# A change to a kernel

A Trainium2 kernel in raw Bass. Each change is traced through the code before it is run; then its result is given, and at the end why.

## The inputs

From the reference program:

~~~python
kernel_name = 'mk_hybrid_d2_jaxref_r8_174a96'
~~~

The reference program's inputs, by name, type and shape:

~~~text
L0_attn_a_x: float32 [2, 1024, 128]
L0_attn_a_Wq: float32 [1024, 128]
L0_attn_a_Wk: float32 [256, 128]
L0_attn_a_Wv: float32 [256, 128]
L0_attn_a_Wo: float32 [128, 1024]
L0_attn_a_qA: float32 [8, 128]
L0_attn_a_qB: float32 [1024, 8]
L0_attn_a_kA: float32 [8, 128]
L0_attn_a_kB: float32 [256, 8]
L0_attn_a_vA: float32 [8, 128]
L0_attn_a_vB: float32 [256, 8]
L0_attn_a_oA: float32 [8, 1024]
L0_attn_a_oB: float32 [128, 8]
L0_attn_b_Wq: float32 [128, 128]
L0_attn_b_bq: float32 [128]
L0_attn_b_Wk: float32 [128, 128]
L0_attn_b_bk: float32 [128]
L0_attn_b_Wv: float32 [128, 128]
L0_attn_b_bv: float32 [128]
L0_attn_b_Wo: float32 [128, 128]
L0_attn_b_bo: float32 [128]
L0_ffn_gate_query: float32 [16, 128]
L0_ffn_log_temp: float32 []
L0_ffn_w1: float32 [16, 128, 512]
L0_ffn_b1: float32 [16, 512]
L0_ffn_w2: float32 [16, 512, 128]
L0_ffn_b2: float32 [16, 128]
L1_attn_a_Wq: float32 [128, 128]
L1_attn_a_Wk: float32 [128, 128]
L1_attn_a_Wv: float32 [128, 128]
L1_attn_a_Wo: float32 [128, 128]
L1_attn_b_time_decay: float32 [128]
L1_attn_b_time_first: float32 [128]
L1_attn_b_time_mix_k: float32 [1, 1, 128]
L1_attn_b_time_mix_v: float32 [1, 1, 128]
L1_attn_b_time_mix_r: float32 [1, 1, 128]
L1_attn_b_W_key: float32 [128, 128]
L1_attn_b_W_value: float32 [128, 128]
L1_attn_b_W_receptance: float32 [128, 128]
L1_attn_b_W_output: float32 [128, 128]
L1_ffn_ln1_w: float32 [128]
L1_ffn_c_attn_w: float32 [128, 384]
L1_ffn_c_proj_w: float32 [128, 128]
L1_ffn_ln2_w: float32 [128]
L1_ffn_router_w: float32 [128, 8]
L1_ffn_w1: float32 [128, 2048]
L1_ffn_w2: float32 [2048, 128]
~~~

## The kernel

This version passes the check below. Parts that the changes do not touch are left out, as marked.

~~~python
from contextlib import ExitStack, contextmanager
import concourse.bass as bass
from concourse import mybir
import numpy as np
F32 = mybir.dt.float32
U32 = mybir.dt.uint32
BF16 = mybir.dt.bfloat16
F32R = mybir.dt.float32r
ALU = mybir.AluOpType
ACT = mybir.ActivationFunctionType
AX = mybir.AxisListType.X
P = 128
B, T = 2, 1024
NT = T // P
TT = B * NT
N = B * T
HALF = 512
# ... lines 18 to 26 left out
E1, F1, TOPK = 8, 256, 2
class Stage:
# ... lines 29 to 32 left out
    def sb(self, name, shape, dt=F32):
        self.names[name] = self.names.get(name, 0) + 1
        if self.names[name] > 1:
            name = f"{name}_{self.names[name]}"
        return self.ctx.enter_context(self.nc.sbuf_tensor(name, shape, dt))
@contextmanager
def phase(S, n_sems):
    sems = S.pool[:n_sems]
    with S.nc.Block() as block:
        yield block, sems
    nums = [s.num for s in sems]
    S.nc.multi_engine_barrier(list(S.nc.engines), sems_to_clear=range(min(nums), max(nums) + 1))
# ... lines 45 to 56 left out
def load(S, pairs):
    with phase(S, 1) as (block, (landed,)):
        @block.sync
        def _(sp):
            for dst, src in pairs:
                sp.dma_start(dst, src).then_inc(landed, 16)
            sp.wait_ge(landed, 16 * len(pairs))
def layer_norm(S, src, wcol=None):
    with phase(S, 6) as (block, (dve_done, var_ready, std_ready, xn_ready, tp_ready, tp_read)):
        @block.vector
        def _(dve):
            ch = Chain(dve, dve_done)
            for t in range(TT):
                ch.mark(dve.bn_stats(S.stats[:, t, :], src[:, t, :]))
            ch.wait()
            for t in range(TT):
                ch.mark(dve.bn_aggr(S.mv[:, t, :], S.stats[:, t, :]))
            ch.wait()
            dve.tensor_scalar(S.rstd[:], S.mv[:, :, 1], 1e-5, None, ALU.add).then_inc(var_ready, 1)
            dve.wait_ge(std_ready, 1)
            ch.link(dve.reciprocal(S.rstd[:], S.rstd[:]))
            for t in range(TT):
                dve.tensor_scalar(S.XN[:, t, :], src[:, t, :], S.mv[:, t, 0:1], S.rstd[:, t:t + 1],
                                  ALU.subtract, ALU.mult).then_inc(xn_ready, 1)
        @block.tensor
        def _(pe):
            for g in range(TT // 4):
                pe.wait_ge(xn_ready, 4 * g + 4)
                if g >= 2:
                    pe.wait_ge(tp_read, g - 1)
                for k in range(4):
                    t = pe.transpose(S.PS[:, g % 2, k * P:(k + 1) * P], S.XN[:, 4 * g + k, :], S.ident[:])
                t.then_inc(tp_ready, 1)
        @block.scalar
        def _(act):
            act.wait_ge(var_ready, 1)
            act.activation(S.rstd[:], S.rstd[:], ACT.Sqrt).then_inc(std_ready, 1)
            for g in range(TT // 4):
                act.wait_ge(tp_ready, g + 1)
                act.activation(S.XTf[:, g * HALF:(g + 1) * HALF], S.PS[:, g % 2, :], ACT.Copy,
                               scale=1.0 if wcol is None else wcol).then_inc(tp_read, 1)
# ... lines 98 to 101 left out
def products(S, units):
    on_dve = [u.add_scale is not None or (n % 2 == 0 and u.func is None) for n, u in enumerate(units)]
    before = [sum(on_dve[:n + 1]) for n in range(len(units))]
    def used(u):
        return max(sl.stop for sl, _ in u.chains)
    with phase(S, 3) as (block, (bank_ready, dve_read, act_read)):
        @block.tensor
        def _(pe):
            for n, u in enumerate(units):
                if n >= 4:
                    if on_dve[n - 4]:
                        pe.wait_ge(dve_read, before[n - 4])
                    else:
                        pe.wait_ge(act_read, n - 3 - before[n - 4])
                for sl, chain in u.chains:
                    for i, (lhsT, rhs) in enumerate(chain):
                        m = pe.matmul(S.PS[0:u.rows, n % 4, sl], lhsT, rhs, start=i == 0, stop=i == len(chain) - 1)
                m.then_inc(bank_ready, 1)
        @block.vector
        def _(dve):
            for n, u in enumerate(units):
                if not on_dve[n]:
                    continue
                dve.wait_ge(bank_ready, n + 1)
                bank = S.PS[0:u.rows, n % 4, 0:used(u)]
                if u.add_scale is not None:
                    dve.scalar_tensor_tensor(u.dst, bank, u.add_scale, u.dst, ALU.mult, ALU.add).then_inc(dve_read, 1)
                elif u.scale is not None:
                    dve.tensor_scalar(u.dst, bank, u.scale, None, ALU.mult).then_inc(dve_read, 1)
                elif u.bias is not None:
                    dve.tensor_scalar(u.dst, bank, u.bias, None, ALU.add).then_inc(dve_read, 1)
                else:
                    dve.tensor_copy(u.dst, bank).then_inc(dve_read, 1)
        @block.scalar
        def _(act):
            for n, u in enumerate(units):
                if on_dve[n]:
                    continue
                act.wait_ge(bank_ready, n + 1)
                bank = S.PS[0:u.rows, n % 4, 0:used(u)]
                act.activation(u.dst, bank, u.func or (ACT.Identity if u.bias is not None else ACT.Copy),
                               bias=u.bias if u.bias is not None else 0.0,
                               scale=u.scale if u.scale is not None else 1.0).then_inc(act_read, 1)
def channel_units(S, w, dst, src=None, bias=None, func=None, scale=None):
    src = S.XTf if src is None else src
    return [Unit([(slice(0, HALF), [(w, src[:, n * HALF:(n + 1) * HALF])])], dst[:, n * HALF:(n + 1) * HALF],
                 bias=bias, func=func, scale=scale) for n in range(N // HALF)]
def token_units(S, w, dst, src=None, bias_row=None, add_scale=None):
    src = S.XTf if src is None else src
# ... lines 151 to 168 left out
def row_groups(nk):
    if nk(NT - 1) == 1:
        return [(0, 1, 2, 3), (4, 5, 6, 7)]
    return [(j,) for pair in zip(range(NT - 1, 3, -1), range(4)) for j in pair]
# ... lines 173 to 198 left out
def attention(S, F, nh, nk, tri, use_max):
    units, groups = units_of(nk), row_groups(nk)
    nu, nr, lead, PS = len(units), len(groups), use_max, S.PS
    at = schedule(nh, nk, lead, F.group, F.row_sums, F.after)
    BUFS, BUFP = 4, S.Pt.shape[1]
    with phase(S, 26) as (block, sems):
# ... lines 205 to 220 left out
        def lo_part(eng, U, c0, done):
# ... lines 222 to 226 left out
            eng.tensor_tensor(S.Pl[:, b, c0:HALF], S.Pt[:, b, c0:HALF], S.Ph[:, b, c0:HALF].bitcast(F32),
                              ALU.subtract).then_inc(done, 1)
# ... lines 229 to 231 left out
        def rows_bank(e, w):
            m = turn_of[e] % 2
            return PS[:, 2 * m:2 * m + 2, :].rearrange("p a c -> p (a c)")[:, 0:w]
# ... lines 235 to 237 left out
        def _(sp):
            def load_c(h):
                sp.wait_ge(c_copied, h + 1)
                if h >= BUFS:
                    sp.wait_ge(cols_ready, (h - BUFS + 1) * nu)
                    if F.row_sums:
                        sp.wait_ge(spread_done, 2 * (h - BUFS + 1))
                for i, rows in enumerate(F.c_rows(h)):
                    sp.dma_start(rows, S.ct[24 * i:24 * (i + 1), h % 2, :]).then_inc(c_loaded[h % BUFS], 16)
            def load_head(h):
                if not F.n_load:
                    return
                if h >= BUFS:
                    sp.wait_ge(cols_ready, (h - BUFS + 1) * nu)
                F.load(sp, h, loaded[h % BUFS])
# ... lines 253 to 278 left out
        def _(pe):
# ... lines 280 to 293 left out
            for events in at:
                for what, h, i in events:
# ... lines 296 to 315 left out
                    elif what == "cols":
# ... lines 317 to 330 left out
                        bank = PS[:, banks[U % len(banks)], :]
# ... lines 332 to 339 left out
                    elif what == "values_hi":
# ... lines 341 to 346 left out
                        start, out = h % F.group == 0 and kt == 0, PS[0:F.m, 6 + side, c0:HALF]
# ... lines 348 to 356 left out
                    elif what == "values_lo" and not whole(h * nu + i):
# ... lines 358 to 360 left out
                        pe.matmul(PS[0:F.m, 6 + side, c0:HALF], F.v_tile(h, kt), S.Pl[:, U % BUFP, c0:HALF],
# ... lines 362 to 413 left out
        def _(act):
            for events in at:
                for what, h, i in events:
                    if what == "cols":
# ... lines 418 to 422 left out
                        b, bank = U % BUFP, PS[:, banks[U % len(banks)], c0:HALF]
# ... lines 424 to 426 left out
                    elif what == "row_sum":
# ... lines 428 to 433 left out
                        act.activation(S.idle[:], rows_bank(("rows", h, i), T), ACT.Exp, bias=S.nmax[:, h % 2, j:j + 1],
# ... lines 435 to 437 left out
class NarrowHeads:
# ... lines 439 to 441 left out
        self.after = (3, 4, 1) if use_max else (4, 6, 1)
        self.whole_every, self.hi_every, self.lo_every = (0, 0, 3) if use_max else (0, 2, 2)
        self.S, self.parts, self.b, self.OT = S, parts, b, OT
    def load(self, sp, h, sem):
        qp, kp = self.parts
        for i in range(3):
            sp.dma_start(self.S.Qst[24 * i:24 * (i + 1), h % 4, :],
                         qp[h, i, :, self.b, :].unsqueeze(0).to_broadcast([3, HD8, T])).then_inc(sem, 16)
        sp.dma_start(self.S.Kst[0:72, h % 4, :],
                     kp[h, :, :, self.b, :].rearrange("j r t -> (j r) t").unsqueeze(0).to_broadcast([3, 24, T])).then_inc(sem, 16)
    def rows_mm(self, pe, h, j, out, c0, c1, stop):
        S = self.S
# ... lines 454 to 456 left out
        S = self.S
# ... lines 458 to 462 left out
        S, c = self.S, HD8 * (h % 4)
        to = S.Vm[:, h % 4, :, 0:64].rearrange("p t (i c) -> p t i c", i=2)[:, :, :, c:c + HD8]
# ... lines 465 to 467 left out
    def divide(self, dve, h, side, step, divided):
        S, g = self.S, h // 4
        n, cols, ch = 2 * g + side, slice(side * HALF, (side + 1) * HALF), slice(32 * g, 32 * (g + 1))
        bank = S.PS[:, 6 + side, :]
        dve.tensor_copy(S.Ou[ch, side, :], bank[32:64, :]).then_inc(step, 1)
        dve.tensor_copy(S.Rs[ch, side, :], bank[64:96, :]).then_inc(step, 1)
        done = 2 * n + (n == NH // 2 - 1)
        dve.wait_ge(step, done + 1)
        dve.tensor_tensor(S.Ou[ch, side, :], bank[0:32, :], S.Ou[ch, side, :], ALU.add).then_inc(divided, 1)
        if h == NH - 1:
            dve.wait_ge(step, done + 2)
            dve.reciprocal(S.Rs[:, side, :], S.Rs[:, side, :]).then_inc(step, 1)
            dve.wait_ge(step, done + 3)
            dve.wait_ge(divided, n + 1)
            dve.tensor_tensor(self.OT[:, self.b, cols], S.Ou[:, side, :], S.Rs[:, side, :], ALU.mult)
def split_heads(S, jobs, V):
    chunks = [(x, dst, b) for x, dst in jobs for b in range(B)]
    with phase(S, 5) as (block, (part_done, rest_done, stored, zeroed, v_hi)):
        @block.gpsimd
        def _(pool):
            for b in range(B):
                hi, lo = S.Vs[:, b, :, 0, :], S.Vs[:, b, :, 1, :]
                pool.tensor_copy(hi, V[:, b]).then_inc(v_hi, 1)
                pool.wait_ge(v_hi, b + 1)
                pool.tensor_tensor(lo, V[:, b], hi.bitcast(F32), ALU.subtract)
            for h in range(4):
                pool.tensor_copy(S.Vm[:, h, :, :], S.rowmask[:, h:h + 1, :].to_broadcast([P, NT, 96]))
        @block.scalar
        def _(act):
            for n, (x, dst, b) in enumerate(chunks):
                xb = split_b(x)[:, b, :]
                if n >= 2:
                    act.wait_ge(stored, 48 * (n - 1))
                for i in range(3):
                    if i:
                        act.wait_ge(rest_done, 2 * n + i)
                    act.activation(S.parts[:, n % 2, i, :], xb, ACT.Copy).then_inc(part_done, 1)
        @block.vector
        def _(dve):
            for n, (x, dst, b) in enumerate(chunks):
                xb = split_b(x)[:, b, :]
                for i in range(2):
                    dve.wait_ge(part_done, 3 * n + i + 1)
                    dve.tensor_tensor(xb, xb, S.parts[:, n % 2, i, :], ALU.subtract).then_inc(rest_done, 1)
                if n < 2:
                    dve.memset((S.Qst, S.Kst)[n][64:128, :, :], 0.0).then_inc(zeroed, 1)
            dve.wait_ge(zeroed, 2)
            dve.memset(S.Kst[96:99, :, :], 1.0)
        @block.sync
        def _(sp):
            for n, (x, dst, b) in enumerate(chunks):
                sp.wait_ge(part_done, 3 * n + 3)
                if n >= 1:
                    sp.wait_ge(stored, 48 * n)
                for i in range(3):
                    sp.dma_start(dst[:, i, :, b, :], S.parts[:, n % 2, i, :]).then_inc(stored, 16)
            sp.wait_ge(stored, 48 * len(chunks))
def narrow_attention(S, Q, K, V, OT, nk, tri, use_max):
    with ExitStack() as ctx:
        outer, S.ctx = S.ctx, ctx
        S.Qst, S.Kst = S.sb("q_stack", [P, 4, T], BF16), S.sb("k_stack", [P, 4, T], BF16)
        S.parts = S.sb("parts", [P, 2, 3, T], BF16)
        S.Vm = S.sb("v_masked", [P, 4, NT, 96], F32R)
        S.Rs, S.Ou = S.sb("sum_inv", [P, 2, HALF]), S.sb("o_sum", [P, 2, HALF])
        S.Pt, S.Ph, S.Pl = (S.sb(n, [P, 8, HALF], dt) for n, dt in (("probs", F32), ("probs_hi", F32R), ("probs_lo", F32R)))
        S.Vs = S.sb("v_split", [P, B, NT, 2, P], F32R)
        V = V.rearrange("p (b t c) -> p b t c", b=B, c=P)
        split_heads(S, [(Q, S.q_parts), (K, S.k_parts)], V)
        with S.nc.Fori(0, B) as b:
            F = NarrowHeads(S, (S.q_parts, S.k_parts), b, split_b(OT), use_max)
            attention(S, F, NH, nk, tri, use_max)
        S.ctx = outer
def split_b(t):
    return t.rearrange("p (b t) -> p b t", b=B)
class WideHeads:
# ... lines 543 to 545 left out
    after = 3, 4, 1
    def __init__(self, S, Kh, Kl, V, OT):
        self.S, self.Kh, self.Kl, self.V, self.OT = S, Kh, Kl, V, OT
# ... lines 549 to 558 left out
    def c_rows(self, h):
        return [self.S.crow[0:3, h % 4, :], self.S.irow[0:3, h % 4, :]]
    def prepare_v(self, pool, h, step):
        hi, lo, v = self.S.Vm[:, :, :, 0:HD], self.S.Vm[:, :, :, HD:P], self.V[:, :, :, 0:HD]
        pool.tensor_copy(hi, v).then_inc(step, 1)
        pool.wait_ge(step, 1)
        pool.tensor_tensor(lo, v, hi.bitcast(F32), ALU.subtract).then_inc(step, 1)
    def v_tile(self, h, kt):
        return self.S.Vm[:, h // REP, kt, :]
    def spread(self, pe, h, side, out):
        return pe.matmul(out, self.S.ones_b[:], self.S.irow[:, h % 4, side * HALF:(side + 1) * HALF], start=True, stop=True)
    def divide(self, dve, h, side, step, divided, inv):
        S, n, ch = self.S, 2 * h + side, slice(HD * (h % 2), HD * (h % 2 + 1))
        bank, o = S.PS[:, 6 + side, :], S.Ou[ch, side, :]
        dve.tensor_copy(o, bank[HD:P, :]).then_inc(step, 1)
        dve.wait_ge(step, 2 * n + 1)
        dve.tensor_tensor(o, bank[0:HD, :], o, ALU.add).then_inc(step, 1)
        dve.wait_ge(step, 2 * n + 2)
        dve.tensor_tensor(self.OT[ch, h // REP, h % REP // 2, side * HALF:(side + 1) * HALF], o, inv[ch, :], ALU.mult).then_inc(divided, 1)
def attention_l0a(S, D):
    with ExitStack() as ctx:
        outer, S.ctx = S.ctx, ctx
        V = S.sb("l0a_v", [P, B, NT, P])
        Kh, Kl = S.sb("l0a_kh", [P, B, T], F32R), S.sb("l0a_kl", [P, B, T], F32R)
        S.Qw = S.sb("l0a_qw", [P, B * REP, T], F32R)
        S.crow, S.irow = S.sb("l0a_crow", [P, 4, T], BF16), S.sb("l0a_irow", [P, 4, T], BF16)
        S.Vm, S.Ou = S.sb("l0a_vm", [P, B, NT, P], F32R), S.sb("l0a_ou", [P, 2, HALF])
        S.idle = S.sb("l0a_idle", [P, T], BF16)
        W = S.sb("l0a_w", [P, 896])
# ... lines 588 to 594 stand in the diff
                pool.memset(S.crow[:], 0.0)
                pool.memset(S.irow[:], 0.0)
        with S.nc.Fori(0, NKV) as g:
            load(S, [(W[:], D["l0a_w"][g]), (lb[:], D["l0a_lb"][g]), (wo[:], D["l0a_wo"][g]), (oa[:], D["l0a_oa"][g])])
            lora = [(slice(0, HALF), [(la[:, 0, :], lb[:, 0:512])], W[:, 0:512]),
                    (slice(0, 256), [(la[:, 1, :], lb[:, 512:768])], W[:, 512:768]),
                    (slice(0, 128), [(la[:, 2, :], lb[:, 768:896])], W[:, 768:896]),
                    (slice(0, 128), [(oa[:, 0:P], ob[:])], wo[:, 0, :]),
# ... lines 603 to 612 stand in the diff
                             for h in range(REP)]
                    jobs += [(b, W[:, 0:128], W[:, 128:256], HD ** -0.5, heads[0:2]),
                             (b, W[:, 256:384], W[:, 384:512], HD ** -0.5, heads[2:4]),
                             (b, W[:, 512:640], W[:, 640:768], 1.0, [(slice(0, P), Kh[:, b, :], Kl[:, b, :])])]
                rope_project(S, split_b(S.XTf), jobs, cosT, sinT, t_cos, t_sin, t_sum, t_hi)
            Vf, units = V.rearrange("p b t c -> p (b t) c"), []
            for t4 in range(TT // 4):
                chains = [(slice(k * P, (k + 1) * P), [(S.XTf[:, (4 * t4 + k) * P:(4 * t4 + k + 1) * P], W[:, 768:896])])
                          for k in range(4)]
                units.append(Unit(chains, Vf[:, 4 * t4:4 * t4 + 4, :].rearrange("p t c -> p (t c)")))
            products(S, units)
            with ExitStack() as S.ctx:
                S.Pt, S.Ph, S.Pl = (S.sb("l0a_" + n, [P, 6, HALF], dt) for n, dt in (("p", F32), ("ph", F32R), ("pl", F32R)))
                attention(S, WideHeads(S, Kh, Kl, V, OT), B * REP, lambda j: NT, None, True)
            units = []
            for t4 in range(TT // 4):
                b, tok = divmod(4 * t4, NT)
                chains = [(slice(k * P, (k + 1) * P),
                           [(OT[:, b, i, (tok + k) * P:(tok + k + 1) * P], wo[:, i, :]) for i in range(2)])
                          for k in range(4)]
                units.append(Unit(chains, S.X[:, 4 * t4:4 * t4 + 4, :].rearrange("p t c -> p (t c)"), add_scale=1.0))
            products(S, units)
        S.ctx = outer
def rope_project(S, x, jobs, cosT, sinT, t_cos, t_sin, t_sum, t_hi):
    units = [(job, n) for job in jobs for n in range(T // HALF)]
    with phase(S, 6) as (block, (bank_ready, bank_read, summed, hi_done, lo_done, copied)):
        @block.tensor
        def _(pe):
            for u, ((b, w, ws, scale, targets), n) in enumerate(units):
                if u >= 2:
                    pe.wait_ge(bank_read, 2 * (u - 1))
                xn = x[:, b, n * HALF:(n + 1) * HALF]
                pe.matmul(S.PS[:, 2 * (u % 2), :], w, xn, start=True, stop=True)
                pe.matmul(S.PS[:, 2 * (u % 2) + 1, :], ws, xn, start=True, stop=True).then_inc(bank_ready, 1)
        @block.vector
        def _(dve):
# ... lines 649 to 655 left out
            for u, ((b, w, ws, scale, targets), n) in enumerate(units):
# ... lines 657 to 660 left out
                dve.tensor_tensor(t_cos[:, u % 2, :], S.PS[:, 2 * (u % 2), :], cosT[:, t0:t0 + HALF],
                                  ALU.mult).then_inc(bank_read, 1)
                dve.tensor_tensor(t_sin[:, u % 2, :], S.PS[:, 2 * (u % 2) + 1, :], sinT[:, t0:t0 + HALF],
# ... lines 664 to 668 left out
        def _(pool):
            for u, ((b, w, ws, scale, targets), n) in enumerate(units):
                pool.wait_ge(bank_read, 2 * (u + 1))
                if u >= 2:
                    pool.wait_ge(lo_done, u - 1)
                    pool.wait_ge(copied, u - 1)
                pool.tensor_tensor(t_sum[:, u % 2, :], t_cos[:, u % 2, :], t_sin[:, u % 2, :], ALU.add).then_inc(summed, 1)
        @block.scalar
        def _(act):
            for u, ((b, w, ws, scale, targets), n) in enumerate(units):
                act.wait_ge(summed, u + 1)
                act.activation(t_hi[:, u % 2, :], t_sum[:, u % 2, :], ACT.Copy, scale=scale).then_inc(hi_done, 1)
                for ch, hi, lo in targets:
                    ins = act.activation(hi[:, n * HALF:(n + 1) * HALF], t_sum[ch, u % 2, :], ACT.Copy, scale=scale)
                ins.then_inc(copied, 1)
def moe_l0(S, D):
    with ExitStack() as ctx:
        outer, S.ctx = S.ctx, ctx
# ... lines 687 to 698 left out
        eB, aB = place[:, 0:T], place[:, T:2 * T]
        dg = place[:, 2 * T:2 * T + 2 * R * CAP].rearrange("p (i r c) -> p i r c", i=2, r=R)
        OHT = S.sb("onehot_t", [P, NS, T])
        XG = S.sb("x_gathered", [P, E0, B, CAP])
        EO = S.sb("expert_out", [P, B, NS // B, P])
        W1, W2 = S.sb("moe_w1", [P, E0, DFF0]), S.sb("moe_w2", [P, E0, 4, P])
        b1, b2 = S.sb("moe_b1", [P, E0, 4]), S.sb("moe_b2", [P, 4, P])
        H = S.sb("moe_h", [P, 2, 4, B * CAP])
        XT = split_b(S.XTf)
        PS = S.PS
        with phase(S, 9) as (block, (lg, dve_done, to_act, from_act, tp, bc, spread, columns, landed)):
            psl = PS[:, 0, 0:NT * R].rearrange("p (j r) -> p j r", r=R)
            psB = PS[0:R, 2:4, :].rearrange("p a c -> p (a c)")
            psv = PS[:, 1, 0:R]
            @block.sync
            def _(sp):
                for q in range(4):
                    es = slice(4 * q, 4 * q + 4)
                    sp.dma_start(W1[:, es, :], D["l0f_w1"][q].rearrange("e p f -> p e f")).then_inc(landed, 16)
                    sp.dma_start(W2[:, es, :, :].rearrange("p e f c -> p (e f) c"),
                                 D["l0f_w2"][q].rearrange("e (f p) c -> p (e f) c", p=P)).then_inc(landed, 16)
                    sp.dma_start(b1[:, es, :], D["l0f_b1"][q]).then_inc(landed, 16)
                    for i in range(4):
                        sp.dma_start(b2[CAP * i:CAP * (i + 1), q, :],
                                     D["l0f_b2"][q, i:i + 1, :].to_broadcast([CAP, P])).then_inc(landed, 16)
                sp.wait_ge(landed, 16 * 7 * 4)
            @block.tensor
            def _(pe):
# ... lines 727 to 740 left out
                for i in range(2):
                    pe.wait_ge(spread, i + 1)
                    for c in range(2):
                        m = pe.matmul(PS[:, 4 + 2 * i + c, :], S.ones[0:R, :],
# ... lines 745 to 767 left out
            def _(dve):
# ... lines 769 to 825 left out
                for i, out in enumerate((IB, GB)):
                    dve.wait_ge(tp, 2 * SINK - 1 + i + 1)
                    ch.link(dve.tensor_copy(out[:], PS[:, 4 + 2 * i:6 + 2 * i, :].rearrange("p a c -> p (a c)")))
# ... lines 829 to 843 left out
        with phase(S, 4) as (block, (h_ready, gelu_done, eo_ready, eo_read)):
            @block.tensor
            def _(pe):
                def up(e):
                    if e >= 2:
                        pe.wait_ge(gelu_done, 4 * (e - 1))
                    for f in range(4):
                        m = pe.matmul(PS[:, e % 2, f * 64:(f + 1) * 64], W1[:, e, f * P:(f + 1) * P],
                                      XG[:, e, :, :].rearrange("p b c -> p (b c)"), start=True, stop=True)
                    m.then_inc(h_ready, 1)
                def down(e):
                    q, i = divmod(e, 4)
                    pe.wait_ge(gelu_done, 4 * (e + 1))
                    if i == 0 and q >= 2:
                        pe.wait_ge(eo_read, 2 * (q - 1))
                    for b in range(B):
                        for f in range(4):
                            m = pe.matmul(PS[CAP * i:CAP * (i + 1), 2 + 2 * (q % 2) + b, 0:P],
                                          H[:, e % 2, f, b * CAP:(b + 1) * CAP], W2[:, e, f, :], start=f == 0, stop=f == 3)
# ... lines 863 to 869 left out
            def _(act):
                for e in range(E0):
                    act.wait_ge(h_ready, e + 1)
                    if e >= 2:
                        act.wait_ge(eo_ready, e - 1)
                    for f in range(4):
                        act.activation(H[:, e % 2, f, :], PS[:, e % 2, f * 64:(f + 1) * 64], ACT.Gelu_apprx_tanh,
                                       bias=b1[:, e, f:f + 1]).then_inc(gelu_done, 1)
            @block.gpsimd
            def _(pool):
                for s in range(NS - POOL_SLOTS, NS):
                    pool.tensor_scalar(OHT[:, s, :], S.iota[:], idxc[:, s:s + 1], gc[:, s:s + 1],
                                       ALU.is_equal, ALU.mult)
            @block.vector
            def _(dve):
                for q in range(4):
                    for s in range(q * (NS - POOL_SLOTS) // 4, (q + 1) * (NS - POOL_SLOTS) // 4):
                        dve.tensor_scalar(OHT[:, s, :], S.iota[:], idxc[:, s:s + 1], gc[:, s:s + 1],
                                          ALU.is_equal, ALU.mult)
                    dve.wait_ge(eo_ready, 4 * (q + 1))
                    for b in range(B):
                        dve.tensor_tensor(EO[:, b, q, :], PS[:, 2 + 2 * (q % 2) + b, 0:P], b2[:, q, :],
                                          ALU.add).then_inc(eo_read, 1)
# ... lines 893 to 901 left out
        S.ctx = outer
def attention_l0b(S, D):
    with ExitStack() as ctx:
        outer, S.ctx = S.ctx, ctx
# ... lines 906 to 911 left out
        with phase(S, 4) as (block, (squared, summed, rooted, done)):
            @block.gpsimd
            def _(pool):
                for i, t in enumerate((Q, K)):
                    pool.tensor_tensor(sq[:, i, :], t[:], t[:], ALU.mult).then_inc(squared, 1)
            @block.tensor
            def _(pe):
                for i in range(2):
                    pe.wait_ge(squared, i + 1)
                    for n in range(4):
                        m = pe.matmul(S.PS[:, 4 * i + n, :], S.group[:], sq[:, i, n * HALF:(n + 1) * HALF],
                                      start=True, stop=True)
                    m.then_inc(summed, 1)
            @block.scalar
            def _(act):
                for i in range(2):
                    act.wait_ge(summed, i + 1)
                    act.activation(sq[:, i, :], S.PS[:, 4 * i:4 * i + 4, :].rearrange("p a c -> p (a c)"),
                                   ACT.Sqrt).then_inc(rooted, 1)
            @block.vector
            def _(dve):
                ch = Chain(dve, done)
                for i, t in enumerate((Q, K)):
                    dve.wait_ge(rooted, i + 1)
                    ch.link(dve.tensor_scalar(sq[:, i, :], sq[:, i, :], 1e-8, None, ALU.max))
                    ch.link(dve.reciprocal(sq[:, i, :], sq[:, i, :]))
                    ch.mark(dve.scalar_tensor_tensor(t[:], t[:], L0B_SCALE if i == 0 else 1.0, sq[:, i, :],
                                                     ALU.mult, ALU.mult))
        narrow_attention(S, Q, K, V, OT, lambda j: j + 1, "diag", False)
        products(S, token_units(S, w["o"], S.X, src=OT, bias_row=S.bo[:], add_scale=0.5))
        S.ctx = outer
def attention_l1a(S, D):
    with ExitStack() as ctx:
        outer, S.ctx = S.ctx, ctx
# ... lines 946 to 951 left out
        S.ctx = outer
def block_l1(S, D):
    with ExitStack() as ctx:
        outer, S.ctx = S.ctx, ctx
        Y = S.sb("l1f_y", [P, TT, P])
        with phase(S, 1) as (block, (copied,)):
            @block.vector
            def _(dve):
                dve.tensor_copy(Y[:], S.XN[:]).then_inc(copied, 1)
        layer_norm(S, Y, wcol=S.ln1[:])
        with ExitStack() as inner:
            S.ctx = inner
            Q, K, V, OT = (S.sb(f"l1f_{x}", [P, N]) for x in "qkvo")
            wa = S.w["c_attn"]
            products(S, channel_units(S, wa[:, 0:P], Q, scale=HD8 ** -0.5) + channel_units(S, wa[:, P:2 * P], K)
                     + token_units(S, wa[:, 2 * P:3 * P], V.rearrange("p (t c) -> p t c", c=P)))
            narrow_attention(S, Q, K, V, OT, lambda j: j + 1, "diag", True)
            products(S, token_units(S, S.w["c_proj"], Y, src=OT, add_scale=1.0))
        S.ctx = ctx
        layer_norm(S, Y, wcol=S.ln2[:])
        moe_l1(S, D, Y)
        with phase(S, 1) as (block, (added,)):
            @block.vector
            def _(dve):
                dve.tensor_tensor(S.X[:], S.X[:], Y[:], ALU.add).then_inc(added, 1)
        S.ctx = outer
def moe_l1(S, D, Y):
    lo, ex = S.sb("rt_l", [P, TT, E1]), S.sb("rt_e", [P, TT, E1])
    mx, sm = S.sb("rt_m", [P, TT]), S.sb("rt_s", [P, TT])
# ... lines 981 to 989 stand in the diff
            for t in range(TT):
                m = pe.matmul(psr[:, t, :], S.XTf[:, t * P:(t + 1) * P], S.w["router"], start=True, stop=True)
            m.then_inc(routed, 1)
        @block.scalar
        def _(act):
            act.wait_ge(shifted, 1)
            act.activation(ex[:], lo[:], ACT.Exp).then_inc(exped, 1)
        @block.vector
        def _(dve):
            ch = Chain(dve, done)
            def wide(x):
                return x.to_broadcast([P, TT, E1])
            dve.wait_ge(routed, 1)
            ch.link(dve.tensor_reduce(mx[:], psr, AX, ALU.max))
            dve.tensor_tensor(lo[:], psr, wide(mx[:].unsqueeze(2)), ALU.subtract).then_inc(shifted, 1)
            dve.wait_ge(exped, 1)
            ch.link(dve.tensor_reduce(sm[:], ex[:], AX, ALU.add))
            ch.link(dve.reciprocal(sm[:], sm[:]))
            ch.link(dve.tensor_tensor(ex[:], ex[:], wide(sm[:].unsqueeze(2)), ALU.mult))
            for t in range(TT):
                ch.mark(dve.max(t8[:, t, :], ex[:, t, :]))
            ch.wait()
            for t in range(TT):
                ch.mark(dve.max_index(i8[:, t, :], t8[:, t, :], ex[:, t, :]))
            ch.wait()
            ch.link(dve.tensor_copy(if8[:], i8[:]))
            ch.link(dve.tensor_tensor(sm[:].unsqueeze(2), t8[:, :, 0:1], t8[:, :, 1:2], ALU.add))
            ch.link(dve.reciprocal(sm[:], sm[:]))
            ch.link(dve.tensor_tensor(t8[:, :, 0:2], t8[:, :, 0:2], sm[:].unsqueeze(2).to_broadcast([P, TT, 2]), ALU.mult))
            iota8 = S.iota[:, 0:E1].unsqueeze(1).to_broadcast([P, TT, E1])
            for i, g in enumerate((gate, g2)):
# ... lines 1021 to 1070 stand in the diff
        outer, S.ctx = S.ctx, ctx
        T1 = T + 1
        Xs = S.sb("rw_x", [P, B, T1])
        mix = S.sb("rw_mix", [P, N])
        K, V, R = (S.sb(f"rw_{x}", [P, N]) for x in "kvr")
        O, Pn, Qn = (S.sb(f"rw_{x}", [P, B, T1]) for x in ("o", "pn", "qn"))
        A, Bc, A2, B2 = (S.sb(f"rw_{x}", [P, N]) for x in ("a", "bc", "a2", "b2"))
        om, wdec = S.sb("rw_om", [P, 3]), S.sb("rw_w", [P, 1])
        mixb = split_b(mix)
        with phase(S, 2) as (block, (done, to_act)):
            @block.vector
            def _(dve):
                dve.memset(Xs[:, :, 0:1], 0.0)
                dve.memset(O[:, :, 0:1], -1e38)
                dve.memset(Pn[:, :, 0:1], 0.0)
                dve.memset(Qn[:, :, 0:1], 0.0)
                dve.tensor_copy(Xs[:, :, 1:T1], split_b(S.XTf))
                dve.tensor_scalar(om[:], S.tmix[:], -1.0, 1.0, ALU.mult, ALU.add)
                dve.wait_ge(to_act, 1)
                dve.tensor_scalar(wdec[:], wdec[:], -1.0, None, ALU.mult)
            @block.scalar
            def _(act):
                act.activation(wdec[:], S.tdecay[:], ACT.Exp).then_inc(to_act, 1)
        for i, (name, dst) in enumerate((("k", K), ("v", V), ("r", R))):
            with phase(S, 1) as (block, (done,)):
                @block.vector
                def _(dve):
                    ch = Chain(dve, done)
                    ch.link(dve.tensor_scalar(mixb, Xs[:, :, 1:T1], S.tmix[:, i:i + 1], None, ALU.mult))
                    dve.scalar_tensor_tensor(mixb, Xs[:, :, 0:T], om[:, i:i + 1], mixb, ALU.mult, ALU.add)
            products(S, channel_units(S, S.w["rwkv"][name], dst, src=mix, func=ACT.Sigmoid if name == "r" else None))
        u = S.tfirst[:]
        with phase(S, 3) as (block, (dve_done, exp_in, exp_out)):
            @block.vector
            def _(dve):
                ch = Chain(dve, dve_done)
                nexp = 0
                for b in range(B):
# ... lines 1109 to 1111 left out
                    prev, cur = slice(0, T), slice(1, T1)
                    ch.link(dve.tensor_tensor_scan(O[:, b, cur], wdec[:].to_broadcast([P, T]), k, -1e38, ALU.add, ALU.max))
# ... lines 1114 to 1118 left out
                for b in range(B):
# ... lines 1120 to 1122 left out
                    prev, cur = slice(0, T), slice(1, T1)
# ... lines 1124 to 1136 left out
            def _(act):
                for b in range(B):
                    for i, x in enumerate((A, Bc, A2, B2)):
                        act.wait_ge(exp_in, 4 * b + i + 1)
                        xb = split_b(x)[:, b, :]
                        act.activation(xb, xb, ACT.Exp).then_inc(exp_out, 1)
        products(S, token_units(S, S.w["rwkv"]["o"], S.X, src=K, add_scale=1.0))
        S.ctx = outer
SQUARES = ["l0b_q", "l0b_k", "l0b_v", "l0b_o", "l1a_q", "l1a_k", "l1a_v", "l1a_o", "c_proj",
           "rw_k", "rw_v", "rw_r", "rw_o"]
PACKED = [(n, P) for n in SQUARES + ["ident", "hidden", "hidden_t", "group", "ones"]] + [
    ("c_attn", 3 * P), ("router", E1), ("gq", E0), ("bq", 1), ("bk", 1), ("ln1", 1), ("ln2", 1), ("tmix", 3),
    ("tdecay", 1), ("tfirst", 1), ("iota", T), ("tokid", NT)]
def program(nc, D, out, layers=range(8)):
    with ExitStack() as ctx:
        S = Stage(nc, ctx)
        S.X, S.XN = S.sb("x_res", [P, TT, P]), S.sb("x_norm", [P, TT, P])
        S.XTf = S.sb("x_norm_t", [P, N])
        S.stats, S.mv, S.rstd = S.sb("ln_stats", [P, TT, 6]), S.sb("ln_mv", [P, TT, 2]), S.sb("ln_rstd", [P, TT])
        S.PS = ctx.enter_context(nc.psum_tensor("psum_banks", [P, 8, HALF], F32))
# ... lines 1157 to 1159 left out
        S.ident, S.group, S.ones, S.iota, S.tokid = (at[x] for x in ("ident", "group", "ones", "iota", "tokid"))
        S.bq, S.bk, S.ln1, S.ln2, S.tmix, S.tdecay, S.tfirst = (at[x] for x in
                                                                ("bq", "bk", "ln1", "ln2", "tmix", "tdecay", "tfirst"))
        S.gq = at["gq"]
        S.rowmask = S.sb("rowmask", [P, 4, 96])
        S.ident_b, S.ones_b, S.tri_q = (S.sb(x, [P, P], BF16) for x in ("ident_b", "ones_b", "tri_q"))
        S.tri_k = S.sb("tri_k", [P, HALF], BF16)
        S.w = {"L0_attn_b": {x: at[f"l0b_{x}"] for x in "qkvo"}, "L1_attn_a": {x: at[f"l1a_{x}"] for x in "qkvo"},
               "c_attn": at["c_attn"], "c_proj": at["c_proj"], "router": at["router"],
               "rwkv": {x: at[f"rw_{x}"] for x in "kvro"}}
        S.bv, S.bo = S.sb("bv", [1, P]), S.sb("bo", [1, P])
        S.ltemp = S.sb("ltemp", [P, 1])
        S.nmax, S.cs, S.ct = S.sb("neg_max", [P, 2, NT]), S.sb("c_split", [P, 2, 6, NT], BF16), S.sb("c_turned", [6 * NT, 2, P], BF16)
        S.rsum = S.sb("row_sums", [P, 2, NT])
        S.q_parts, S.k_parts = (nc.dram_tensor(n, (NH, 3, HD8, B, T), BF16).ap() for n in ("q_parts", "k_parts"))
        load(S, [(S.X[:], D["x"].rearrange("(t p) c -> p t c", p=P)), (packed[:], D["packed"]),
                 (S.rowmask[:], D["rowmask"].to_broadcast([P, 4, 96])), (S.bv[:], D["bv"]), (S.bo[:], D["bo"]),
                 (S.ltemp[:], D["ltemp"].to_broadcast([P, 1]))])
        with phase(S, 1) as (block, (narrowed,)):
            @block.vector
            def _(dve):
                dve.memset(S.ones_b[:], 1.0)
                dve.tensor_copy(S.ident_b[:], S.ident[:])
                dve.tensor_copy(S.tri_q[:], at["hidden"])
                dve.tensor_copy(S.tri_k.rearrange("p (r q) -> p r q", q=P), at["hidden_t"].unsqueeze(1).to_broadcast([P, 4, P]))
# ... lines 1185 to 1188 left out
        with phase(S, 1) as (block, (stored,)):
            @block.sync
            def _(sp):
                sp.dma_start(out.rearrange("(t p) c -> p t c", p=P), S.X[:]).then_inc(stored, 16)
                sp.wait_ge(stored, 16)
def layouts(i):
    f = np.float32
    D = {"x": i["L0_attn_a_x"].reshape(N, P)}
    tr = np.transpose
# ... lines 1198 to 1200 left out
    for g in range(NKV):
        q, k, v = [], [], []
        for pair in range(2):
            h0 = g * REP + 2 * pair
            for order in (half, swap):
                q += [h0 * HD + order, (h0 + 1) * HD + order]
        for order in (half, swap):
            k += [g * HD + order] * 2
        v = [g * HD + np.arange(HD)] * 2
        cols.append((np.concatenate(q), np.concatenate(k), np.concatenate(v)))
    def per_group(q, k, v):
        return np.stack([np.concatenate([tr(q[c[0]]), tr(k[c[1]]), tr(v[c[2]])], axis=1) for c in cols])
    D["l0a_w"] = per_group(i["L0_attn_a_Wq"], i["L0_attn_a_Wk"], i["L0_attn_a_Wv"])
    D["l0a_lb"] = per_group(i["L0_attn_a_qB"], i["L0_attn_a_kB"], i["L0_attn_a_vB"])
    D["l0a_la"] = np.stack([i["L0_attn_a_qA"], i["L0_attn_a_kA"], i["L0_attn_a_vA"]], axis=1)
    D["l0a_wo"] = tr(tr(i["L0_attn_a_Wo"]).reshape(NKV, 2, P, P), (0, 2, 1, 3))
    D["l0a_oa"] = tr(i["L0_attn_a_oA"].reshape(RANK, NKV, 2 * P), (1, 0, 2))
    D["l0a_ob"] = tr(i["L0_attn_a_oB"])
    for n, src in zip(SQUARES, ["L0_attn_b_Wq", "L0_attn_b_Wk", "L0_attn_b_Wv", "L0_attn_b_Wo", "L1_attn_a_Wq", "L1_attn_a_Wk",
                                "L1_attn_a_Wv", "L1_attn_a_Wo", None, "L1_attn_b_W_key", "L1_attn_b_W_value",
                                "L1_attn_b_W_receptance", "L1_attn_b_W_output"]):
        D[n] = tr(i[src]) if src else i["L1_ffn_c_proj_w"]
    D["c_attn"], D["router"], D["gq"] = i["L1_ffn_c_attn_w"], i["L1_ffn_router_w"], tr(i["L0_ffn_gate_query"])
    D["bq"], D["bk"] = i["L0_attn_b_bq"].reshape(P, 1), i["L0_attn_b_bk"].reshape(P, 1)
    D["bv"], D["bo"] = i["L0_attn_b_bv"].reshape(1, P), i["L0_attn_b_bo"].reshape(1, P)
    D["ltemp"] = i["L0_ffn_log_temp"].reshape(1, 1)
    D["ln1"], D["ln2"] = i["L1_ffn_ln1_w"].reshape(P, 1), i["L1_ffn_ln2_w"].reshape(P, 1)
    D["tmix"] = np.stack([i[f"L1_attn_b_time_mix_{x}"].reshape(P) for x in "kvr"], axis=1)
    D["tdecay"], D["tfirst"] = i["L1_attn_b_time_decay"].reshape(P, 1), i["L1_attn_b_time_first"].reshape(P, 1)
    D["l0f_w1"] = i["L0_ffn_w1"].reshape(4, 4, P, DFF0)
# ... lines 1231 to 1238 stand in the diff
    D["group"] = np.kron(np.eye(NH, dtype=f), np.ones((HD8, HD8), f))
    D["iota"] = np.tile(np.arange(T, dtype=f), (P, 1))
    D["tokid"] = (np.arange(P)[:, None] + P * np.arange(NT)[None, :]).astype(f)
    D["rowmask"] = np.concatenate([np.zeros((4, 64), f), np.kron(np.eye(4, dtype=f), np.ones((1, HD8), f))], 1)[None]
    inv = (f(1) / np.power(f(10000.0), np.arange(0, HD, 2, dtype=f) / f(HD))).astype(f)
    ang = np.arange(T, dtype=f)[:, None] * inv[None, :]
    c, s = tr(np.cos(ang)), tr(np.sin(ang))
    D["rope_cos"], D["rope_sin"] = np.concatenate([c] * 4), np.concatenate([-s, s] * 2)
    D["packed"] = np.concatenate([D.pop(n) for n, w in PACKED], axis=1)
    return {n: np.ascontiguousarray(a) for n, a in D.items()}
def kernel(**inputs):
    import concourse.bacc as bacc
    from concourse.bass_utils import run_bass_kernel_spmd
    arrays = layouts({n: np.asarray(a) for n, a in inputs.items()})
    nc = bacc.Bacc("TRN2", target_bir_lowering=False, num_devices=1)
    D = {n: nc.dram_tensor(f"in_{n}", a.shape, mybir.dt.from_np(a.dtype), kind="ExternalInput").ap()
         for n, a in arrays.items()}
    out = nc.dram_tensor("out_x", (N, P), F32, kind="ExternalOutput").ap()
    program(nc, D, out)
    r = run_bass_kernel_spmd(nc, [{f"in_{n}": a for n, a in arrays.items()}], core_ids=[0])
    return r.results[0]["out_x"].reshape(B, T, P)
~~~

## The check

Each version is built for the chip and then run in the instruction-level simulator with its race detector on. The run must end, and the outputs must be finite and agree with the reference within bounds. A version can fail by a data race, a semaphore race, a deadlock, NaN or inf, wrong values, a read of memory that it has not written, or a refusal by the build. The simulator fills memory that was never written with NaN and refuses most reads of bytes that still belong to an earlier tile.

## Change 1, to the kernel above

~~~diff
--- before.py
+++ after.py
@@ -588,7 +588,8 @@
         lb, la = S.sb("l0a_lb", [RANK, 896]), S.sb("l0a_la", [RANK, 3, P])
         wo, oa, ob = S.sb("l0a_wo", [P, 2, P]), S.sb("l0a_oa", [RANK, 2 * P]), S.sb("l0a_ob", [RANK, P])
         OT = S.sb("l0a_ot", [P, B, 2, T])
-        load(S, [(la[:], D["l0a_la"]), (ob[:], D["l0a_ob"])])
+        cosT, sinT = S.sb("l0a_cos", [P, T]), S.sb("l0a_sin", [P, T])
+        load(S, [(la[:], D["l0a_la"]), (ob[:], D["l0a_ob"]), (cosT[:], D["rope_cos"]), (sinT[:], D["rope_sin"])])
         with phase(S, 1) as (block, (set_up,)):
             @block.gpsimd
             def _(pool):
@@ -603,10 +604,8 @@
                     (slice(0, 128), [(oa[:, P:2 * P], ob[:])], wo[:, 1, :])]
             products(S, [Unit([(sl, ch)], dst, add_scale=LORA_SCALE) for sl, ch, dst in lora])
             with ExitStack() as S.ctx:
-                cosT, sinT = S.sb("l0a_cos", [P, T]), S.sb("l0a_sin", [P, T])
                 t_cos, t_sin = S.sb("l0a_tc", [P, 2, HALF]), S.sb("l0a_ts", [P, 2, HALF])
                 t_sum, t_hi = S.sb("l0a_sum", [P, 2, HALF]), S.sb("l0a_hi", [P, 2, HALF], F32R)
-                load(S, [(cosT[:], D["rope_cos"]), (sinT[:], D["rope_sin"])])
                 jobs = []
                 for b in range(B):
                     heads = [(slice(HD * (h % 2), HD * (h % 2 + 1)), S.Qw[0:HD, REP * b + h, :], S.Qw[HD:P, REP * b + h, :])
@@ -981,9 +980,16 @@
     t8, i8, if8 = S.sb("rt_t8", [P, TT, 8]), S.sb("rt_i8", [P, TT, 8], U32), S.sb("rt_f8", [P, TT, 8])
     gate, g2 = S.sb("rt_g", [P, TT, E1]), S.sb("rt_g2", [P, TT, E1])
     H = S.sb("l1f_h", [P, 4, N])
-    W1, W2 = S.sb("l1f_w1", [P, 2 * F1]), S.sb("l1f_w2", [P, 4, P])
+    W1, W2 = S.sb("l1f_w1", [P, 2, 2 * F1]), S.sb("l1f_w2", [P, 2, 4, P])
     PS = S.PS
-    with phase(S, 4) as (block, (routed, shifted, exped, done)):
+    def load_pair(sp, i, pair, landed):
+        sp.dma_start(W1[:, i, :], D["l1f_w1"][pair]).then_inc(landed, 16)
+        sp.dma_start(W2[:, i, :, :], D["l1f_w2"][pair].rearrange("(f p) c -> p f c", p=P)).then_inc(landed, 16)
+    with phase(S, 5) as (block, (routed, shifted, exped, done, first)):
+        @block.sync
+        def _(sp):
+            load_pair(sp, 0, 0, first)
+            sp.wait_ge(first, 32)
         psr = PS[:, 0, 0:TT * E1].rearrange("p (t e) -> p t e", e=E1)
         @block.tensor
         def _(pe):
@@ -1021,50 +1027,56 @@
                 ch.link(dve.tensor_tensor(g[:], wide(if8[:, :, i:i + 1]), iota8, ALU.is_equal))
                 ch.link(dve.tensor_tensor(g[:], g[:], wide(t8[:, :, i:i + 1]), ALU.mult))
             ch.link(dve.tensor_tensor(gate[:], gate[:], g2[:], ALU.add))
-    with S.nc.Fori(0, E1 // 2) as ep:
-        with phase(S, 5) as (block, (landed, h_ready, gelu_done, y_ready, y_read)):
+    with S.nc.Fori(0, E1 // 4) as body:
+        with phase(S, 6) as (block, (landed, following, h_ready, gelu_done, y_ready, y_read)):
             @block.sync
             def _(sp):
-                sp.dma_start(W1[:], D["l1f_w1"][ep]).then_inc(landed, 16)
-                sp.dma_start(W2[:], D["l1f_w2"][ep].rearrange("(f p) c -> p f c", p=P)).then_inc(landed, 16)
+                load_pair(sp, 1, body * 2 + 1, landed)
+                sp.wait_ge(y_ready, 8)
+                load_pair(sp, 0, body * 2 + 2, following)
                 sp.wait_ge(landed, 32)
+                sp.wait_ge(following, 32)
             @block.tensor
             def _(pe):
-                pe.wait_ge(landed, 32)
-                for u in range(16):
-                    f, n = divmod(u, 4)
-                    if u >= 4:
-                        pe.wait_ge(gelu_done, u - 3)
-                    pe.matmul(PS[:, u % 4, :], W1[:, f * P:(f + 1) * P], S.XTf[:, n * HALF:(n + 1) * HALF],
-                              start=True, stop=True).then_inc(h_ready, 1)
-                for u in range(8):
-                    e, g = divmod(u, 4)
-                    pe.wait_ge(gelu_done, 8 * (e + 1))
-                    if u >= 4:
-                        pe.wait_ge(y_read, 4 * (u - 3))
-                    for k in range(4):
-                        t = 4 * g + k
-                        for f in range(2):
-                            m = pe.matmul(PS[:, 4 + u % 4, k * P:(k + 1) * P], H[:, 2 * e + f, t * P:(t + 1) * P],
-                                          W2[:, 2 * e + f, :], start=f == 0, stop=f == 1)
-                    m.then_inc(y_ready, 1)
+                for i in range(2):
+                    if i:
+                        pe.wait_ge(landed, 32)
+                    for u in range(16):
+                        f, n = divmod(u, 4)
+                        if 16 * i + u >= 4:
+                            pe.wait_ge(gelu_done, 16 * i + u - 3)
+                        pe.matmul(PS[:, u % 4, :], W1[:, i, f * P:(f + 1) * P], S.XTf[:, n * HALF:(n + 1) * HALF],
+                                  start=True, stop=True).then_inc(h_ready, 1)
+                    for u in range(8):
+                        e, g = divmod(u, 4)
+                        pe.wait_ge(gelu_done, 16 * i + 8 * (e + 1))
+                        if 8 * i + u >= 4:
+                            pe.wait_ge(y_read, 4 * (8 * i + u - 3))
+                        for k in range(4):
+                            t = 4 * g + k
+                            for f in range(2):
+                                m = pe.matmul(PS[:, 4 + u % 4, k * P:(k + 1) * P], H[:, 2 * e + f, t * P:(t + 1) * P],
+                                              W2[:, i, 2 * e + f, :], start=f == 0, stop=f == 1)
+                        m.then_inc(y_ready, 1)
             @block.scalar
             def _(act):
-                for u in range(16):
-                    f, n = divmod(u, 4)
+                for u in range(32):
+                    f, n = divmod(u % 16, 4)
                     act.wait_ge(h_ready, u + 1)
+                    if u == 16:
+                        act.wait_ge(y_ready, 8)
                     act.activation(H[:, f, n * HALF:(n + 1) * HALF], PS[:, u % 4, :], ACT.Gelu).then_inc(gelu_done, 1)
             @block.vector
             def _(dve):
-                for u in range(8):
-                    e, g = divmod(u, 4)
+                for u in range(16):
+                    i, e, g = u // 8, u % 8 // 4, u % 4
                     dve.wait_ge(y_ready, u + 1)
-                    if e == 1:
-                        dve.wait_ge(y_read, 4 * g + 4)
+                    if u >= 4:
+                        dve.wait_ge(y_read, 4 * (u - 3))
                     for k in range(4):
                         t = 4 * g + k
                         dve.scalar_tensor_tensor(Y[:, t, :], PS[:, 4 + u % 4, k * P:(k + 1) * P],
-                                                 gate.rearrange("p t (a e) -> p a t e", e=2)[:, ep, t, e:e + 1],
+                                                 gate.rearrange("p t (a e) -> p a t e", e=4)[:, body, t, 2 * i + e:2 * i + e + 1],
                                                  Y[:, t, :], ALU.mult, ALU.add).then_inc(y_read, 1)
 def rwkv(S, D):
     with ExitStack() as ctx:
@@ -1231,8 +1243,9 @@
     D["l0f_w2"] = i["L0_ffn_w2"].reshape(4, 4, DFF0, P)
     D["l0f_b1"] = tr(i["L0_ffn_b1"].reshape(4, 4, 4, P), (0, 3, 1, 2))
     D["l0f_b2"] = i["L0_ffn_b2"].reshape(4, 4, P)
-    D["l1f_w1"] = tr(i["L1_ffn_w1"].reshape(P, 4, 2 * F1), (1, 0, 2))
-    D["l1f_w2"] = i["L1_ffn_w2"].reshape(4, 2 * F1, P)
+    again = [*range(E1 // 2), 0]
+    D["l1f_w1"] = tr(i["L1_ffn_w1"].reshape(P, E1 // 2, 2 * F1), (1, 0, 2))[again]
+    D["l1f_w2"] = i["L1_ffn_w2"].reshape(E1 // 2, 2 * F1, P)[again]
     D["ident"], D["ones"] = np.eye(P, dtype=f), np.ones((P, P), f)
     hidden = np.where(np.arange(P)[None, :] > np.arange(P)[:, None], f(MASKED), f(0))
     D["hidden"], D["hidden_t"] = hidden, np.ascontiguousarray(tr(hidden))
~~~

### Trace

1. The hunks, in order.
- `attention_l0a`: `cosT`, `sinT` ([P, T] fp32) move from the inner `ExitStack` to the outer context. Their DMAs join the load ahead of `Fori(0, NKV)`.
- `rope_project` block: the inner allocation and the per-group load go.
- `moe_l1` buffers: `W1` becomes [P, 2, 512], `W2` [P, 2, 4, P]. `load_pair` is new; the router phase takes 5 semaphores and gains a sync block that fills slot 0.
- `moe_l1` loop: `Fori(0, E1 // 4)`, two pairs per body, 6 semaphores. All four streams are renumbered, and the gate view uses `e=4`.
- `layouts`: `l1f_w1` and `l1f_w2` gain a fifth entry, a copy of pair 0.

2. Names and lifetime of `cosT`. The allocation follows `outer, S.ctx = S.ctx, ctx`, so it belongs to `ctx`, which lasts through the loop. The load ends on `sp.wait_ge(landed, 16 * len(pairs))`, 64 for four DMAs, and the phase then meets `multi_engine_barrier`. DVE reads `cosT[:, t0:t0 + HALF]` only after that. Does anything overwrite the tables between groups? The printed uses are reads, and tensors of the inner stacks receive other space while `ctx` is open. Shapes: `c` is [32, 1024], four copies make [128, 1024]; `[-s, s] * 2` makes the same. Closed.

3. Space in `attention_l0a`. The peak is now in attention, where the tables (8 KiB) stay beside `S.Pt`, `S.Ph`, `S.Pl`. In KiB per partition, with REP = 4 from `heads[2:4]`: V 8, Kh and Kl 16, Qw 32, crow and irow 16, Vm 8, Ou 4, idle 2, W 3.5, lb 3.5, la 1.5, wo 1, oa 1, ob 0.5, OT 16, tables 8. That is 121, and the three probability buffers add 36, giving 157.
Stage tensors: X, XN, XTf 24; packed is 3753 columns, 14.7; rowmask 1.5; the bf16 constants 1.75; bv and bo 1; statistics and small tensors about 1.4. That is about 44.3, so about 201.3 in all. The Trainium skill's SBUF page gives about 208 KiB usable, leaving over 6 KiB on the printed tensors. Allocations in omitted lines, if any, are not in this sum. In the MoE the growth is 4 KiB beside H 32 and Y 8, far below that peak.

4. First fill of slot 0. `load_pair(sp, 0, 0, first)` issues two DMAs of 16 on `first`, and `sp.wait_ge(first, 32)` demands both. Nothing in the router phase reads W1 or W2. Does anything else use these bytes at that time? They are fresh allocations, and earlier phases ended at barriers. The PE in body 0 reads slot 0 with no wait of its own; the barrier after the `first` wait orders it. Closed.

5. Indices. `body` is 0, 1. Slot 1 takes `body * 2 + 1` = 1, 3; slot 0 takes `body * 2 + 2` = 2, 4. Does 4 leave the DRAM tensor? `again` is [0, 1, 2, 3, 0], so both arrays have five entries and index 4 is a finite copy that no matmul reads. Pairs computed: body 0 uses 0 then 1, body 1 uses 2 then 3. The source [P, 512] matches `W1[:, i, :]`, and the rearranged [P, 4, P] matches `W2[:, i, :, :]`. The index is an arithmetic expression of the loop variable; such expressions are lowered to register operations.

6. Overwrite of slot 0 while pair 0 is still read? Sync waits `y_ready, 8` before the load. `y_ready` reaches 8 on the last matmul of down unit 7 with i = 0. All 16 up matmuls reading `W1[:, 0]` and all down matmuls reading `W2[:, 0]` were issued earlier; the tensor-engine page states that MATMULs start and complete in program order. For i = 1 only slot 1 is read, so the write is free. The load of slot 1 at body start touches what the prior body read, behind the barrier. Does an early LDWEIGHTS pull break the wait on slot 1? `pe.wait_ge(landed, 32)` precedes the first slot 1 matmul in the stream. Closed.

7. DMA semaphores. `landed` collects exactly two DMAs, both required by 32; `following` has its own two. The DMA page warns about sharing one semaphore among DMAs in flight when a partial count is awaited; here each wait takes the full total. Sync waits both before the barrier clears them, so no increment can come late. Body 1 finds slot 0 filled with pair 2.

8. Up banks, U = 16i + u. The bank is u % 4, last used by U - 4, whose gelu is number U - 3: `wait_ge(gelu_done, 16 * i + u - 3)`. U = 4 waits 1; U = 16 waits 13; U = 31 waits 28. ACT reads bank u % 4 after `h_ready, u + 1`, for u up to 31. PE and ACT never hold one bank together. In the router phase `psr` uses bank 0, but a barrier stands between.

9. H reuse. ACT unit 16 writes `H[:, 0, 0:512]`, which pair 0's down units read. `act.wait_ge(y_ready, 8)` stands before it, and later units follow in ACT order. Down for i = 1 waits 24 at e = 0, meaning gelu units 16 to 23, which are f = 0 and 1 for every n; at e = 1 it waits 32. The indices `2 * e + f` fit `divmod(u % 16, 4)`.

10. Down banks, D = 8i + u. Bank 4 + u % 4 was last read by DVE unit D - 4, four increments per unit, so completion is `4 * (D - 3)`. D = 4 waits 4; D = 8 waits 20; D = 15 waits 48. This matches the code. DVE waits `y_ready, u + 1`, up to 16, and 16 increments exist.

11. DVE chain on Y. Unit u updates `Y[:, 4g..4g+3]`, last updated at u - 4. Its wait `4 * (u - 3)` covers that: u = 4 waits 4, u = 8 waits 20, u = 15 waits 48. Since DVE is strict FIFO, the count names the first units. The old wait `4 * g + 4` equals this at u = 4 + g. The next body is behind the barrier.

12. Gate column. With `e=4`, a is 2, and `[:, body, t, 2 * i + e]` selects expert 4·body + 2i + e. Pair 2·body + i, half e, is the same expert. u = 13 in body 1: i = 1, e = 1, expert 7, pair 3. The slice is a [P, 1] fp32 scalar as before.

13. A cycle of waits? Sync issues slot 1 first, then waits on PE, whose i = 0 work needs only ACT and DVE. PE's `landed` wait is met by DMAs already issued, and ACT unit 16 waits for work that precedes unit 16 on PE. No cycle. The 6 semaphores fit the pool, since attention takes 26.

14. Forecast: no fault was found. The riskiest new access is the refill of slot 0 inside the body; `sp.wait_ge(y_ready, 8)` orders it after its readers and `sp.wait_ge(following, 32)` plus the barrier before the next ones. The remaining doubt is space in omitted lines.

Verdict before the run: it passes the check (chance of passing: 91 in 100).

### Result

The version passed the check.

## Why change 1 passed

A near version failed with a semaphore race:

~~~text
SemaphoreRace: SP (I-17475) increments semaphore 100:stage_sem0 from 32 to 48 and is not ordered after PE (I-17585)'s wait for it >= 32, which can be met by SP (I-17466) (incremented it to 16), SP (I-17467) (incremented it to 32) and also by SP (I-17467) (incremented it to 32) and this update: on hardware the wait may pass after either.
~~~

From that version to this one:

~~~diff
--- before.py
+++ after.py
@@ -1029,11 +1029,12 @@
             ch.link(dve.tensor_tensor(gate[:], gate[:], g2[:], ALU.add))
     with S.nc.Fori(0, E1 // 4) as body:
-        with phase(S, 5) as (block, (landed, h_ready, gelu_done, y_ready, y_read)):
+        with phase(S, 6) as (block, (landed, following, h_ready, gelu_done, y_ready, y_read)):
             @block.sync
             def _(sp):
                 load_pair(sp, 1, body * 2 + 1, landed)
                 sp.wait_ge(y_ready, 8)
-                load_pair(sp, 0, body * 2 + 2, landed)
-                sp.wait_ge(landed, 64)
+                load_pair(sp, 0, body * 2 + 2, following)
+                sp.wait_ge(landed, 32)
+                sp.wait_ge(following, 32)
             @block.tensor
             def _(pe):
~~~

The easiest place to break is the pair of loads in one body. PE passes its slot 1 gate on `pe.wait_ge(landed, 32)`, and only two DMAs of 16 may fill that count. Sync issues the slot 0 refill after `sp.wait_ge(y_ready, 8)`, and `y_ready` reaches 8 on pair 0's last down unit, which stands ahead of the `landed` wait in PE's stream. So the refill's increments are ordered neither after that wait nor after the slot 1 increments that it counts.

The line that keeps it right is `load_pair(sp, 0, body * 2 + 2, following)`: the refill counts on its own semaphore, and `landed` can only reach 32 by both slot 1 DMAs.

The near version wrote `load_pair(sp, 0, body * 2 + 2, landed)`. Its message says SP (I-17475) raises the semaphore from 32 to 48, unordered after PE (I-17585)'s wait for >= 32, which different increments can then meet. These are likely the refill's first DMA and the slot 1 gate; the message gives no source lines.

The rule comes from the message, and the DMA page states its ground: engines finish independently, so with DMAs in flight on one semaphore a later one can fill an earlier one's count. On a chip PE could then read `W1` or `W2` slot 1 too early (not run).

The trace in hindsight. The forecast was right. Step 7 decided it: `landed` "collects exactly two DMAs, both required by 32; `following` has its own two", tested against the DMA page's shared-semaphore warning. It did not say that `y_ready` 8 comes from a matmul ahead of PE's `landed` wait, part of the reason a shared semaphore fails here. Recounted: 121 + 36 + 44.3 gives 201.3 KiB; D = 15 waits 48; u = 13 in body 1 reads expert 7. Step 3 left omitted allocations open, and the pass settles that the build found space. Step 2 rested on the printed part of `rope_project`.

To carry over. When a prefetch is added beside a load that another engine waits for, check whether the prefetch's increments can arrive before that wait has passed; if they can, and are not ordered after the increments that the wait counts either, give them a semaphore of their own or let the wait take the full total, even though the issuing queue issues them later.
